# A change to a kernel

A Trainium2 kernel in raw Bass. Each change is traced through the code before it is run; then its result is given, and at the end why.

## The inputs

From the reference program:

~~~python
kernel_name = 'mk_hybrid_d1_jaxref_r8_07c625'
~~~

The reference program's inputs, by name, type and shape:

~~~text
L0_attn_a_x: float32 [16, 256, 128]
L0_attn_a_wq: float32 [128, 128]
L0_attn_a_wk: float32 [128, 128]
L0_attn_a_wv: float32 [128, 128]
L0_attn_b_w_q: float32 [16, 64, 128]
L0_attn_b_w_k: float32 [16, 64, 128]
L0_attn_b_w_v: float32 [16, 64, 128]
L0_attn_b_w_o: float32 [1024, 128]
L0_ffn_W1: float32 [8, 128, 512]
L0_ffn_b1: float32 [8, 512]
L0_ffn_W2: float32 [8, 512, 128]
L0_ffn_b2: float32 [8, 128]
L0_ffn_Wr: float32 [128, 8]
L0_ffn_br: float32 [8]
~~~

## The kernel

This version passes the check below. Parts that the changes do not touch are left out, as marked.

~~~python
from contextlib import ExitStack
import numpy as np
import concourse.bass as bass
from concourse import mybir
F32 = mybir.dt.float32
F32R = mybir.dt.float32r
BF16 = mybir.dt.bfloat16
I32 = mybir.dt.int32
ALU = mybir.AluOpType
ACT = mybir.ActivationFunctionType
AX = mybir.AxisListType
P = 128
NB, M, D = 16, 256, 128
TPB = M // P
NT = NB * TPB
H, DK = 16, 64
NPAIR = H // 2
E, F = 8, 512
FC = F // P
GROUPS = 2
GB = NB // GROUPS
GT = GB * TPB
NJ = GT + E - 1
NL = GROUPS * NJ
W1W = F + FC
W2W = FC * D + D
RING = 4
EPS = 1e-5
SCALE_A = float(1.0 / np.sqrt(np.float32(D)))
SCALE_B = float(1.0 / np.sqrt(np.float32(DK)))
MASKED, HIGHEST = -3.0e38, 3.4e38
YCHUNKS = ((0, 6), (6, 12), (12, 18), (18, NJ))
XCHUNKS = ((0, 4), (4, NJ))
C_ID, C_UP, C_ONE = 0, P, 2 * P
C_ZERO, C_MASK = 3 * P, 4 * P
C_E8 = 5 * P
C_SCAN = C_E8 + E
C_TILE = C_SCAN + E * GT
C_W = C_TILE + NJ * E
def one_pass(ap):
    return ap.bitcast(F32R)
def ds(i, n=1):
    return bass.ds(i, n)
def fixed(v):
    return isinstance(v, int)
def wait(eng, sem, value):
    if not fixed(value) or value > 0:
        eng.wait_ge(sem, value)
def turns(eng, body, first, last, n=2):
    assert first % n == 0 and last % n == 0
    with eng.Fori(first // n, last // n) as turn:
        for u in range(n):
            body(turn * n + u, u)
def peeled(body, first, last, n=2):
    for s in range(first, last):
        body(s, s % n)
def head_at(h):
    return h ^ 1
VT, VW = 8, M
def expert_steps(eng, step, first=0, beside=None):
    second, tail = NJ // RING * RING, NL // RING * RING
    peeled(step, first, 2 * RING, RING)
    turns(eng, step, 2 * RING, second, RING)
    peeled(step, second, second + RING, RING)
    turns(eng, step, second + RING, tail, RING)
    for s in range(tail, NL + 5):
        step(s, s % RING)
        if beside is not None and NL <= s < NL + 4:
            beside(s - NL)
def has(b, n=NB):
    return not fixed(b) or 0 <= b < n
def build(nc, x, wqk_a, wv_a, rope, w_q, w_k, wv_b, w_o, W1, b1t, W2, b2, Wr, br, cst, out):
    ctx = ExitStack()
    with ctx:
        def sb(name, shape, dt=F32):
            return ctx.enter_context(nc.sbuf_tensor(name, shape, dt))
        def sem(name):
            return ctx.enter_context(nc.semaphore(name))
        xs_dram = [nc.dram_tensor(f"xs_dram{g}", [P * NJ, D], F32, kind="Internal").ap() for g in range(GROUPS)]
        ys_dram = [nc.dram_tensor(f"ys_dram{g}", [P * NJ, D], F32, kind="Internal").ap() for g in range(GROUPS)]
        X = sb("X", [P, NT, D])
        CST = sb("CST", [P, C_W])
        ident = CST[:, C_ID:C_ID + P]
        upperb = sb("upperb", [P, P], BF16)
        onesb = sb("onesb", [P, P], BF16)
        half = sb("half", [P, TPB])
        WQK = sb("WQK", [P, 4, D])
        WVA = sb("WVA", [P, D])
        ROPE = sb("ROPE", [P, 2, 2 * M])
        QKh, QKl = (sb(n, [P, H, D]) for n in ("QKh", "QKl"))
        WVBh, WVBl = (sb(n, [P, H * DK]) for n in ("WVBh", "WVBl"))
        WO = sb("WO", [P, NPAIR, D])
        W1S = sb("W1S", [P, E, W1W])
        W2S = sb("W2S", [P, E, W2W])
        WRS = sb("WRS", [P, E])
        BRS = sb("BRS", [P, E])
        LN = {}
        for n in "AFB":
            LN[n] = {
                "stats": sb(f"stats{n}", [P, 2, TPB, 6]), "mv": sb(f"mv{n}", [P, 2, TPB, 2]),
                "var": sb(f"var{n}", [P, 2, TPB]), "rstd": sb(f"rstd{n}", [P, 2, TPB]),
                "out": LN["A"]["out"] if n == "B" else sb(f"ln{n}", [P, 2, TPB, D]),
                "s_stats": sem(f"ln{n}_stats"), "s_mv": sem(f"ln{n}_mv"), "s_var": sem(f"ln{n}_var"),
                "s_rstd": sem(f"ln{n}_rstd"), "s_out": sem(f"ln{n}_out"),
            }
        TOK = sb("TOK", [P, NT, D])
        XY = sb("XY", [P, NL, D])
        lent = XY[:, NJ:NL, :].rearrange("p j d -> p (j d)")
        xs1 = sb("xs1", [P, 2, D])
        w1b1 = sb("w1b1", [P, 2, W1W])
        xnT = sb("xnT", [P, 2, M])
        rot = w1b1[:, :, 0:2 * M]
        qks = lent[:, 4 * TPB * M:4 * TPB * M + 2 * M]
# ... lines 114 to 128 left out
        WQB = yT[0:DK, 0, :, :].rearrange("p a (c d) -> p (a c) d", c=2)
        WKB = yT[0:DK, 1, :, :].rearrange("p a (c d) -> p (a c) d", c=2)
        WVB = pb.rearrange("p a b -> p (a b)")[:, 0:H * DK]
        yflat = yT.rearrange("p a b m -> p (a b m)")
        w2b2 = yflat[:, 0:RING * W2W].rearrange("p (r w) -> p r w", r=RING)
        hT = yflat[:, RING * W2W:RING * W2W + 2 * F].rearrange("p (a c t) -> p a c t", a=2, c=FC)
        fT = sb("fT", [P, 2, M])
        LG = sb("LG", [P, NT, E])
        GATE = sb("GATE", [P, NT])
        POS = sb("POS", [P, NT], I32)
        TE = sb("TE", [P, NL], I32)
        r_mx = sb("r_mx", [P, GT])
        r_sh = sb("r_sh", [P, GT, E])
        r_ex = sb("r_ex", [P, GT, E])
        r_den = sb("r_den", [P, GT])
        r_eq = sb("r_eq", [P, GT, E])
# ... lines 145 to 161 left out
        PS = ctx.enter_context(nc.psum_tensor("PS", [P, 8, 512], F32))
        s_cst, s_x0, s_x1, s_wa, s_wb, s_wr, s_w1, s_w2, s_xs0 = (
            sem(n) for n in ("cst_in", "x_first_in", "x_rest_in", "w_attn_a_in", "w_attn_b_in", "w_router_in",
                             "w1_in", "w2_in", "xs_zeroed"))
        s_castb, s_zero = sem("consts_cast"), sem("zeros_set")
# ... lines 167 to 169 left out
             "out_ps", "x"))
        r_xT_ps, r_xT, r_tok, r_lg_ps, r_lg = (sem("r_" + n) for n in ("xT_ps", "xT", "tok", "lg_ps", "lg"))
        r_step, r_exp, r_pre_ps = (sem("r_" + n) for n in ("step", "exp", "pre_ps"))
        scattered = [sem(f"scattered{k}") for k in range(4)]
        gathered = [sem(f"gathered{k}") for k in range(4)]
        last_gathered = [sem(f"last_gathered{q}") for q in range(4)]
        xs_in = [[sem(f"xs_in{k}_{c}") for c in range(len(XCHUNKS))] for k in range(4)]
        ys_out = [sem(f"ys_out{k}") for k in range(4)]
        f_in, f_xT_ps, f_xT, f_w, f_h_ps, f_gelu, f_y_ps, f_y = (
            sem("f_" + n) for n in ("in", "xT_ps", "xT", "w", "h_ps", "gelu", "y_ps", "y"))
        b_qk_ps, b_qk, b_qkl, b_wv = (sem(n) for n in ("b_qk_ps", "b_qk", "b_qkl", "b_wv"))
        b_comb, b_xT_ps, b_xT, b_xl, b_v_ps, b_v, b_vl, b_out_ps, b_x = (
            sem("b_" + n) for n in ("comb", "xT_ps", "xT", "xl", "v_ps", "v", "vl", "out_ps", "x"))
        b_g_ps, b_g, b_gl, b_s_ps, b_nb, b_exp, b_rinv, b_p, b_pT_ps, b_pTh, b_pT, b_av, b_y = (
            sem("b_h" + n) for n in ("g_ps", "g", "gl", "s_ps", "nb", "exp", "rinv", "p", "pT_ps", "pTh", "pT", "av", "y"))
        dve_waited, pool_waited = sem("dve_waited"), sem("pool_waited")
        x_done, s_out = sem("x_done"), sem("out_stored")
        block = ctx.enter_context(nc.Block())
        @block.sync
        def _(sp):
            xv = x.rearrange("b (t p) d -> p (b t) d", p=P)
            sp.dma_start(CST[:, :], cst).then_inc(s_cst, 16)
            sp.dma_start(X[:, 0:4, :], xv[:, 0:4, :]).then_inc(s_x0, 16)
            sp.dma_start(WQK[:, :, :], wqk_a).then_inc(s_wa, 16)
            sp.dma_start(ROPE[:, :, :], rope).then_inc(s_wa, 16)
            sp.dma_start(WVA[:, :], wv_a).then_inc(s_wa, 16)
            sp.dma_start(WRS[:, :], Wr).then_inc(s_wr, 16)
            sp.dma_start(BRS[:, :], br.rearrange("(a e) -> a e", a=1).to_broadcast([P, E])).then_inc(s_wr, 16)
            sp.dma_start(X[:, 4:NT, :], xv[:, 4:NT, :]).then_inc(s_x1, 16)
            sp.wait_ge(s_zero, 1)
            for g in range(GROUPS):
                sp.dma_start(xs_dram[g].rearrange("(p j) d -> p j d", p=P), XY[:, 0:NJ, :]).then_inc(s_xs0, 16)
            sp.dma_start(W1S[:, :, 0:F], W1.rearrange("e d f -> d e f")).then_inc(s_w1, 16)
            sp.dma_start(W1S[:, :, F:W1W], b1t).then_inc(s_w1, 16)
            for c in range(FC):
                sp.dma_start(W2S[:, :, c * D:(c + 1) * D],
                             W2[:, c * P:(c + 1) * P, :].rearrange("e p d -> p e d")).then_inc(s_w2, 16)
            sp.dma_start(W2S[:, :, FC * D:W2W], b2.rearrange("(a e) d -> a e d", a=1).to_broadcast([P, E, D])
                         ).then_inc(s_w2, 16)
            sp.dma_start(WQB, w_q.rearrange("h k c -> k h c")).then_inc(s_wb, 16)
            sp.dma_start(WKB, w_k.rearrange("h k c -> k h c")).then_inc(s_wb, 16)
            sp.dma_start(WVB, wv_b).then_inc(s_wb, 16)
            sp.dma_start(WO[:, :, :], w_o.rearrange("(a p) d -> p a d", p=P)).then_inc(s_wb, 16)
            for k in range(4):
                g = k % GROUPS
                xsv = xs_dram[g].rearrange("(p j) d -> p j d", p=P)
                ysv = ys_dram[g].rearrange("(p j) d -> p j d", p=P)
                sp.wait_ge(scattered[k], 16 * GT)
                if k >= GROUPS:
                    sp.wait_ge(gathered[k - GROUPS], 16 * GT)
                for c, (j0, j1) in enumerate(XCHUNKS):
                    sp.dma_start(XY[:, g * NJ + j0:g * NJ + j1, :], xsv[:, j0:j1, :]).then_inc(xs_in[k][c], 16)
                if k % 2 == 1:
                    for kk in (k - 1, k):
                        gg = kk % GROUPS
                        yv = ys_dram[gg].rearrange("(p j) d -> p j d", p=P)
                        for j0, j1 in YCHUNKS:
                            sp.wait_ge(f_y, NJ * kk + j1)
                            sp.dma_start(yv[:, j0:j1, :], XY[:, gg * NJ + j0:gg * NJ + j1, :]).then_inc(ys_out[kk], 16)
            ov = out.rearrange("b (t p) d -> p (b t) d", p=P)
            for q in range(8):
                sp.wait_ge(x_done, q + 1)
                sp.dma_start(ov[:, 4 * q:4 * q + 4, :], X[:, 4 * q:4 * q + 4, :]).then_inc(s_out, 16)
            sp.wait_ge(s_out, 8 * 16)
        @block.gpsimd
        def _(pool):
            nc.gpsimd.memset(XY[:, 0:NJ, :], 0.0).then_inc(s_zero, 1)
            pool.wait_ge(s_castb, 1)
            def rstd(ln, n, slot):
                pool.wait_ge(ln["s_var"], n + 1)
                nc.gpsimd.tensor_tensor(ln["rstd"][:, slot, :], ln["var"][:, slot, :], half[:, :],
                                        ALU.pow).then_inc(ln["s_rstd"], 1)
            def scatter(k, t):
                tile = GT * (k % GROUPS) + t
                nc.gpsimd.indirect_dma_start(
                    out=xs_dram[k % GROUPS], out_offset=bass.IndirectOffsetOnAxis(ap=POS[:, tile:tile + 1], axis=0),
                    in_=TOK[:, tile, :], in_offset=None).then_inc(scattered[k], 16)
            def before_scatters(k):
                pool.wait_ge(r_step, STEPS * (k + 1))
                pool.wait_ge(r_tok, GB * (k + 1))
                if k < GROUPS:
                    pool.wait_ge(s_xs0, 32)
                else:
                    for c in range(len(XCHUNKS)):
                        pool.wait_ge(xs_in[k - GROUPS][c], 16)
            def gather(k, t):
                tile = GT * (k % GROUPS) + t
                nc.gpsimd.indirect_dma_start(
                    out=TOK[:, tile, :], out_offset=None, in_=ys_dram[k % GROUPS],
                    in_offset=bass.IndirectOffsetOnAxis(ap=POS[:, tile:tile + 1], axis=0)
                ).then_inc(gathered[k] if k < 3 else last_gathered[t // 4], 16)
            def attn_a(s, u):
                if has(s):
                    rstd(LN["A"], s, u)
                if has(s - 4):
                    rstd(LN["F"], s - 4, u)
                b = s - 1
                if has(b):
                    pool.wait_ge(a_qks, b + 1)
                    wait(pool, a_rope, b)
                    if fixed(b) and b == 0:
                        pool.wait_ge(s_wa, 48)
                    nc.gpsimd.tensor_tensor(rot[:, 1, :], qks[:, :], ROPE[:, 1, :], ALU.mult).then_inc(a_sin, 1)
            peeled(attn_a, 0, 8)
            turns(pool, attn_a, 8, 14)
# ... lines 275 to 277 left out
                    before_scatters(0)
                for t in range(3 * (s - 14), min(3 * (s - 13), GT)):
                    scatter(0, t)
            before_scatters(1)
            for t in range(GT):
                scatter(1, t)
            pool.wait_ge(ys_out[0], 16 * len(YCHUNKS))
            for t in range(GT):
                gather(0, t)
            def attn_b(s, u, more=None):
                hb, fb = s - 1, s - 2
                for h in range(H):
                    b, hh = (hb, h - 2) if h >= 2 else (fb, h - 2 + H)
                    if has(b):
                        pool.wait_ge(b_rinv, b * H + (hh + 1))
                        pool.sem_inc(pool_waited)
                        nc.gpsimd.tensor_scalar(pb[:, hh % 4, 0:P], pb[:, hh % 4, 0:P], rib[:, hh % 4, 0:1], 1.0,
                                                ALU.mult, ALU.mult)
                        nc.gpsimd.tensor_scalar(pb[:, hh % 4, P:3 * P], pb[:, hh % 4, P:3 * P], rib[:, hh % 4, 1:2],
                                                1.0, ALU.mult, ALU.mult).then_inc(b_p, 1)
                    if h == 12 and has(fb):
                        rstd(LN["F"], fb + NB, u)
                    if h == 6 and has(s):
                        rstd(LN["B"], s, u)
                    if more is not None:
                        more(h)
            def gather1(h):
                if h == 0:
                    pool.wait_ge(ys_out[1], 16 * len(YCHUNKS))
                gather(1, h)
            def scatter2(h):
                if h == 0:
                    before_scatters(2)
                scatter(2, h)
            attn_b(0, 0)
            attn_b(1, 1, gather1)
            peeled(attn_b, 2, 4)
            turns(pool, attn_b, 4, 10)
            attn_b(10, 0)
            attn_b(11, 1, scatter2)
            turns(pool, attn_b, 12, 16)
            peeled(attn_b, 16, 18)
            before_scatters(3)
            for t in range(GT):
                scatter(3, t)
            for k in (2, 3):
                pool.wait_ge(ys_out[k], 16 * len(YCHUNKS))
                for t in range(GT):
                    gather(k, t)
        @block.scalar
        def _(act):
            def router_copies(n, tile, slot, bank):
                act.wait_ge(LN["F"]["s_out"], n + 1)
                nc.scalar.copy(TOK[:, ds(tile, TPB), :], LN["F"]["out"][:, slot, :, :]).then_inc(r_tok, 1)
                act.wait_ge(r_xT_ps, n + 1)
                wait(act, r_lg_ps, n - 1)
                nc.scalar.copy(fT[:, slot, :], PS[:, bank, 0:M]).then_inc(r_xT, 1)
            def attn_a(s, u):
                v = (u + 1) % 2
                b = s - 1
                if has(b):
                    act.wait_ge(a_xT_ps, b + 1)
                    wait(act, a_v_ps, b - 1)
                    nc.scalar.copy(xnT[:, v, :], PS[:, 4, 0:M]).then_inc(a_xT, 1)
                b = s - 5
                if has(b):
                    router_copies(b, TPB * b, v, 7)
                b = s - 3
                if has(b):
                    act.wait_ge(a_pT_ps, b + 1)
                    wait(act, a_out_ps, b - 1)
                    nc.scalar.copy(pTa[:, v, :, :], PS[:, 3, :].rearrange("p (t m) -> p t m", t=TPB)).then_inc(a_pT, 1)
                b = s - 1
                if has(b):
                    act.wait_ge(a_qk_ps, b + 1)
                    wait(act, a_sin, b)
                    nc.scalar.copy(qks[:, :], PS[:, 1, :]).then_inc(a_qks, 1)
                b = s - 2
                if has(b):
                    act.wait_ge(a_nb, b + 1)
                    wait(act, a_pT_ps, b - 1)
                    wait(act, a_rinv, b - 1)
                    for i in range(TPB):
                        last = nc.scalar.activation(pa[:, u, i, :], PS[:, 2, i * M:(i + 1) * M], ACT.Exp,
                                                    bias=nba[:, u, i:i + 1], scale=SCALE_A,
                                                    accum_out=rsa[:, u, i:i + 1])
                    last.then_inc(a_exp, 1)
                b = s - 1
                if has(b):
                    act.wait_ge(a_v_ps, b + 1)
                    wait(act, a_out_ps, b - 1)
                    nc.scalar.copy(va[:, v, :, :], PS[:, 5, 0:TPB * D].rearrange("p (t d) -> p t d", t=TPB)).then_inc(a_v, 1)
            def route(k):
                act.wait_ge(r_step, STEPS * k + SHIFT_STEP)
                nc.scalar.activation(r_ex[:, :, :], r_sh[:, :, :], ACT.Exp).then_inc(r_exp, 1)
            def experts(layer):
                n0 = NL * layer
                def ring(j):
                    return n0 if fixed(j) and j < 2 else n0 + (j - 1)
                def step(s, u):
                    w, v = u % 2, (u + 1) % 2
                    j = s - 2
                    if has(j, NL):
                        act.wait_ge(f_xT_ps, n0 + (j + 1))
                        wait(act, f_h_ps, ring(j))
                        nc.scalar.copy(xsT[:, w, :], PS[:, 2 + w, 0:P]).then_inc(f_xT, 1)
                    j = s - 3
                    if has(j, NL):
                        act.wait_ge(f_h_ps, n0 + (j + 1))
                        wait(act, f_y_ps, ring(j))
                        for c in range(FC):
                            last = nc.scalar.activation(hT[:, v, c, :], PS[:, v, c * P:(c + 1) * P], ACT.Gelu,
                                                        bias=w1b1[:, v, F + c:F + c + 1])
                        last.then_inc(f_gelu, 1)
                route(GROUPS * layer + 1)
                expert_steps(act, step, 0, first_quarter if layer == 0 else None)
            def first_quarter(i):
                attn_b(0, 0, 4 * i, 4 * i + 4)
            def qk_parts(q):
                act.wait_ge(b_qk_ps, q + 1)
                nc.scalar.copy(one_pass(QKh[:, 4 * q:4 * q + 4, :]),
                               PS[:, q % 2, :].rearrange("p (h d) -> p h d", h=4)).then_inc(b_qk, 1)
            def attn_b(s, u, h0=0, h1=H):
                hb, fb, v = s - 1, s - 2, (u + 1) % 2
                for h in range(h0, h1):
                    if h % 2 == 0:
                        b, hh = (hb, h - 5) if h >= 5 else (fb, h - 5 + H)
                        if has(b):
                            pair = hh // 2
                            act.wait_ge(b_av, b * H + (hh + 1))
                            if pair == 0:
                                wait(act, b_out_ps, b - 1)
                            nc.scalar.copy(yT[:, v if b is hb else u, pair, :],
                                                  PS[:, 7, 0:M]).then_inc(b_y, 1)
                    if has(hb):
                        cnt = hb * H + h
                        act.wait_ge(b_g_ps, cnt + 1)
                        wait(act, b_s_ps, cnt - 1)
                        nc.scalar.copy(one_pass(gh[:, h % 2, :]), PS[:, 4 + h % 2, P:M])
                        nc.scalar.copy(g0[:, h % 2, :], PS[:, 4 + h % 2, 0:P]).then_inc(b_g, 1)
                        if h < VT:
                            act.wait_ge(b_v_ps, hb * VT + (h + 1))
                            if h == 0:
                                wait(act, b_av, (hb - 1) * H)
                            to = (one_pass(vh[:, v, :]), v1[:, v, :])[h % 2]
                            nc.scalar.copy(to[:, h // 2 * VW:(h // 2 + 1) * VW], PS[:, 4 + h % 2, M:2 * M]
                                           ).then_inc(b_v, 1)
                    if h == 12 and has(s):
                        act.wait_ge(b_xT_ps, s + 1)
                        wait(act, b_s_ps, (s - 1) * H)
                        nc.scalar.copy(one_pass(xh[:, u, :]), PS[:, 4, M:2 * M])
                        nc.scalar.copy(xnT[:, u, :], PS[:, 4, M:2 * M]).then_inc(b_xT, 1)
                    b, hh = (hb, h - 3) if h >= 3 else (fb, h - 3 + H)
                    if has(b):
                        cnt = b * H + hh
                        act.wait_ge(b_pT_ps, cnt + 1)
                        wait(act, b_av, cnt - 1)
                        nc.scalar.copy(one_pass(pTh[:, hh % 2, :]), PS[:, 2 + hh % 2, 0:M]).then_inc(b_pTh, 1)
                    b, hh = (hb, h - 1) if h >= 1 else (fb, H - 1)
                    if has(b):
                        cnt = b * H + hh
                        act.wait_ge(b_nb, cnt + 1)
                        wait(act, b_pT_ps, cnt - 3)
                        wait(act, b_rinv, cnt - 3)
                        r = hh % 4
                        nc.scalar.activation(pb[:, r, 0:P], PS[:, hh % 2, 0:P], ACT.Exp, bias=nbb[:, r, 0:1],
                                             scale=-1.0, accum_out=rsb[:, r, 0:1])
                        nc.scalar.activation(pb[:, r, P:3 * P], PS[:, hh % 2, P:3 * P], ACT.Exp, bias=nbb[:, r, 1:2],
                                             scale=-1.0, accum_out=rsb[:, r, 1:2]).then_inc(b_exp, 1)
                    if h == 14 and has(fb):
                        router_copies(fb + NB, TPB * fb, u, 6)
# ... lines 449 to 453 left out
                attn_a(s, s % 2)
                if s >= NB + 1:
                    qk_parts(s - (NB + 1))
            act.wait_ge(s_wb, 64)
            nc.scalar.copy(one_pass(WVBh[:, :]), WVB).then_inc(b_wv, 1)
            experts(0)
            act.wait_ge(ys_out[1], 16 * len(YCHUNKS))
            peeled(attn_b, 1, 4)
            turns(act, attn_b, 4, 10)
            route(2)
            turns(act, attn_b, 10, 16)
            peeled(attn_b, 16, 18)
            experts(1)
        @block.vector
        def _(dve):
# ... lines 469 to 471 left out
            nc.vector.memset(half[:, :], -0.5).then_inc(s_castb, 1)
            def bn_stats(ln, n, tile, slot):
                dve.sem_inc(dve_waited)
                for i in range(TPB):
                    last = nc.vector.bn_stats(ln["stats"][:, slot, i, :], X[:, ds(tile + i), :])
                last.then_inc(ln["s_stats"], 1)
            def bn_aggr(ln, n, slot):
                dve.wait_ge(ln["s_stats"], n + 1)
                dve.sem_inc(dve_waited)
                for i in range(TPB):
                    last = nc.vector.bn_aggr(ln["mv"][:, slot, i, :], ln["stats"][:, slot, i, :])
                last.then_inc(ln["s_mv"], 1)
            def norm_var(ln, n, slot):
                dve.wait_ge(ln["s_mv"], n + 1)
                nc.vector.tensor_scalar(ln["var"][:, slot, :], ln["mv"][:, slot, :, 1], EPS, None,
                                        ALU.add).then_inc(ln["s_var"], 1)
            def norm_stats(ln, n, tile, slot):
                bn_stats(ln, n, tile, slot)
                bn_aggr(ln, n, slot)
                norm_var(ln, n, slot)
            def norm_apply(ln, n, tile, slot):
                dve.wait_ge(ln["s_rstd"], n + 1)
                for i in range(TPB):
                    last = nc.vector.tensor_scalar(ln["out"][:, slot, i, :], X[:, ds(tile + i), :],
                                                   ln["mv"][:, slot, i, 0:1], ln["rstd"][:, slot, i:i + 1],
                                                   ALU.subtract, ALU.mult)
                last.then_inc(ln["s_out"], 1)
            def logits(n, tile, bank):
                dve.wait_ge(r_lg_ps, n + 1)
                nc.vector.tensor_tensor(LG[:, ds(tile, TPB), :],
                                        PS[:, bank, M:M + TPB * E].rearrange("p (t e) -> p t e", t=TPB),
                                        BRS[:, None, :].to_broadcast([P, TPB, E]), ALU.add).then_inc(r_lg, 1)
            def attn_a(s, u):
                v = (u + 1) % 2
# ... lines 506 to 522 left out
                if has(b):
                    dve.wait_ge(a_x, b + 1)
                    wait(dve, r_tok, b - 1)
                    norm_stats(LN["F"], b, TPB * b, u)
                b = s - 3
# ... lines 528 to 543 left out
                if has(b):
# ... lines 545 to 548 left out
                    dve.wait_ge(a_max, b + 1)
                    nc.vector.tensor_scalar(nba[:, u, :], mxa[:, u, :], -SCALE_A, None, ALU.mult).then_inc(a_nb, 1)
                b = s - 1
                if has(b):
# ... lines 553 to 558 left out
                if has(b):
                    if fixed(b) and b == 0:
                        dve.wait_ge(s_wr, 32)
                    logits(b, TPB * b, 7)
            def route(k, between=None):
                g = k % GROUPS
                t0 = g * GT
                lg = LG[:, t0:t0 + GT, :]
                done = [STEPS * k]
                def then(ins):
                    done[0] += 1
                    ins.then_inc(r_step, 1)
                    if between is not None and done[0] % PACE == 0:
                        n = done[0] % STEPS // PACE
                        between((n if n else PACED) - 1)
                    dve.wait_ge(r_step, done[0])
                def over_e(ap):
                    return ap.unsqueeze(2).to_broadcast([P, GT, E])
                dve.wait_ge(r_lg, GB * (k + 1))
                then(nc.vector.reduce_max(r_mx[:, :], lg, AX.X))
                then(nc.vector.tensor_tensor(r_sh[:, :, :], lg, over_e(r_mx[:, :]), ALU.subtract))
# ... lines 580 to 624 left out
            def experts(layer):
                n0 = NL * layer
                def ring(j):
                    return n0 if fixed(j) and j < 2 else n0 + (j - 1)
                def step(s, u):
                    v, w, r = (u + 1) % 2, u % 2, u % RING
                    if has(s - 2, NL):
                        e = dve.value_load(TE[0:1, ds(s - 2)], min_val=0, max_val=E - 1)
                    j = s - 5
                    if has(j, NL):
                        n = n0 + j
                        dve.wait_ge(f_y_ps, n + 1)
                        nc.vector.tensor_tensor(XY[:, ds(j), :], PS[:, 6 + v, 0:D],
                                                w2b2[:, (u - 5) % RING, FC * D:W2W], ALU.add).then_inc(f_y, 1)
                    j = s - 2
                    if has(j, NL):
                        n = n0 + j
                        if fixed(j) and j == 0 and layer == 0:
                            dve.wait_ge(s_w1, 32)
                            dve.wait_ge(s_w2, 16 * (FC + 1))
                            dve.wait_ge(b_qk_ps, 4)
                        wait(dve, f_h_ps, ring(j))
                        wait(dve, f_gelu, ring(j))
                        nc.vector.tensor_copy(w1b1[:, w, :], W1S[:, ds(e), :])
                        wait(dve, f_y, n0 if fixed(j) and j < RING else n0 + (j - (RING - 1)))
                        nc.vector.tensor_copy(w2b2[:, (u - 2) % RING, :], W2S[:, ds(e), :]).then_inc(f_w, 1)
                    j = s
                    if has(j, NL):
                        for kk in range(GROUPS):
                            for c, (j0, _) in enumerate(XCHUNKS):
                                if fixed(j) and j == (kk * NJ if kk else j0):
                                    dve.wait_ge(xs_in[GROUPS * layer + kk][c], 16)
                        wait(dve, f_xT_ps, ring(j))
                        nc.vector.tensor_copy(xs1[:, w, :], XY[:, ds(j), :]).then_inc(f_in, 1)
                route(GROUPS * layer + 1, lambda i: step(i, i % RING))
                expert_steps(dve, step, PACED, first_quarter if layer == 0 else None)
            def first_quarter(i):
                attn_b(0, 0, 4 * i, 4 * i + 4)
            def qk_parts(q):
                dve.wait_ge(b_qk, q + 1)
                nc.vector.tensor_tensor(one_pass(QKl[:, 4 * q:4 * q + 4, :]),
                                        PS[:, q % 2, :].rearrange("p (h d) -> p h d", h=4),
                                        QKh[:, 4 * q:4 * q + 4, :], ALU.subtract).then_inc(b_qkl, 1)
            def combine(tile, s_inc):
                for i in range(TPB):
                    last = nc.vector.scalar_tensor_tensor(
                        out=X[:, ds(tile + i), :], in0=TOK[:, ds(tile + i), :], scalar=GATE[:, ds(tile + i)],
                        in1=X[:, ds(tile + i), :], op0=ALU.mult, op1=ALU.add)
                if s_inc is not None:
                    last.then_inc(s_inc, 1)
            def attn_b(s, u, h0=0, h1=H):
                hb, fb, v = s - 1, s - 2, (u + 1) % 2
                for h in range(h0, h1):
# ... lines 678 to 714 left out
                    if h == 9 and has(fb):
                        dve.wait_ge(b_out_ps, fb + 1)
                        nc.vector.tensor_tensor(X[:, ds(TPB * fb, TPB), :],
                                                PS[:, 6, 0:TPB * D].rearrange("p (t d) -> p t d", t=TPB),
                                                X[:, ds(TPB * fb, TPB), :], ALU.add).then_inc(b_x, 1)
                    if h == 10 and has(fb):
                        dve.wait_ge(b_x, fb + 1)
                        dve.wait_ge(r_tok, fb + (NB - 1))
                        bn_stats(LN["F"], fb + NB, TPB * fb, u)
                    if h == 11 and has(fb):
# ... lines 725 to 727 left out
                    if h == 13 and has(fb):
                        norm_apply(LN["F"], fb + NB, TPB * fb, u)
                    if h == 15 and has(fb):
                        logits(fb + NB, TPB * fb, 6)
                    if h == 3 and has(s):
                        if fixed(s) and s in (0, GB):
                            dve.wait_ge(gathered[s // GB], 16 * GT)
                        combine(TPB * s, b_comb)
                    if h == 4 and has(s):
                        dve.wait_ge(b_comb, s + 1)
                        wait(dve, b_xT_ps, s - 1)
                        bn_stats(LN["B"], s, TPB * s, u)
                    if h == 5 and has(s):
# ... lines 741 to 754 left out
                attn_a(s, s % 2)
                if s >= NB + 1:
                    qk_parts(s - (NB + 1))
            experts(0)
            dve.wait_ge(b_wv, 1)
            nc.vector.tensor_tensor(one_pass(WVBl[:, :]), WVB, WVBh[:, :], ALU.subtract).then_inc(b_qkl, 1)
            dve.wait_ge(ys_out[1], 16 * len(YCHUNKS))
            peeled(attn_b, 1, 4)
            turns(dve, attn_b, 4, 8)
            peeled(attn_b, 8, 10)
            route(2)
            turns(dve, attn_b, 10, 16)
            peeled(attn_b, 16, 18)
            experts(1)
            dve.wait_ge(gathered[2], 16 * GT)
            for q in range(8):
                if q >= 4:
                    dve.wait_ge(last_gathered[q - 4], 64)
                for b in range(2):
                    combine(4 * q + TPB * b, x_done if b == 1 else None)
        @block.tensor
        def _(pe):
            mm, tr = nc.tensor.matmul, nc.tensor.transpose
            def split(ps, lhs, rhs):
                mm(ps, one_pass(lhs[0]), one_pass(rhs[0]), start=True, stop=False)
                mm(ps, one_pass(lhs[0]), one_pass(rhs[1]), start=False, stop=False)
                return mm(ps, one_pass(lhs[1]), one_pass(rhs[0]), start=False, stop=True)
            def router_T(n, slot, bank):
                pe.wait_ge(LN["F"]["s_out"], n + 1)
                for i in range(TPB):
                    last = tr(PS[:, bank, i * P:(i + 1) * P], LN["F"]["out"][:, slot, i, :], ident)
                last.then_inc(r_xT_ps, 1)
            def router(n, slot, bank):
                pe.wait_ge(r_xT, n + 1)
                for i in range(TPB):
                    last = mm(PS[:, bank, M + i * E:M + (i + 1) * E], fT[:, slot, i * P:(i + 1) * P], WRS[:, :],
                              start=True, stop=True)
                last.then_inc(r_lg_ps, 1)
            def attn_a(s, u):
                v = (u + 1) % 2
                b = s - 1
                if has(b):
                    pe.wait_ge(LN["A"]["s_out"], b + 1)
                    wait(pe, a_xT, b)
                    for i in range(TPB):
# ... lines 800 to 856 left out
            def route(k):
                bank = ROUTE_BANKS[k]
                pe.wait_ge(r_step, STEPS * k + HOT_STEP)
                if k == 2:
                    pe.wait_ge(r_lg, GB * (k + 1))
                hot = r_hot[:, :, :].rearrange("p e t -> p (e t)")
                mm(PS[:, bank, 0:E * GT], upperb[:, :], hot, start=True, stop=True)
                mm(PS[:, bank, E * GT:2 * E * GT], onesb[:, :], hot, start=True, stop=True).then_inc(r_pre_ps, 1)
                if k % GROUPS == 0:
                    pe.wait_ge(r_step, STEPS * k + READ_STEP)
            def experts(layer):
                n0 = NL * layer
                def ring(j):
                    return n0 if fixed(j) and j < 2 else n0 + (j - 1)
                def step(s, u):
                    v, w, r = (u + 1) % 2, u % 2, u % RING
                    j = s - 1
                    if has(j, NL):
                        n = n0 + j
                        pe.wait_ge(f_in, n + 1)
                        wait(pe, f_xT, ring(j))
                        tr(PS[:, 2 + v, 0:P], xs1[:, v, :], ident).then_inc(f_xT_ps, 1)
                    j = s - 3
                    if has(j, NL):
                        n = n0 + j
                        pe.wait_ge(f_xT, n + 1)
                        pe.wait_ge(f_w, n + 1)
                        wait(pe, f_gelu, ring(j))
                        for c in range(FC):
                            last = mm(PS[:, v, c * P:(c + 1) * P], w1b1[:, v, c * P:(c + 1) * P], xsT[:, v, :],
                                      start=True, stop=True)
                        last.then_inc(f_h_ps, 1)
                    j = s - 4
                    if has(j, NL):
                        n = n0 + j
                        pe.wait_ge(f_gelu, n + 1)
                        wait(pe, f_y, ring(j))
                        for c in range(FC):
                            last = mm(PS[:, 6 + w, 0:D], hT[:, w, c, :], w2b2[:, r, c * D:(c + 1) * D],
                                      start=c == 0, stop=c == FC - 1)
                        last.then_inc(f_y_ps, 1)
                route(GROUPS * layer + 1)
                expert_steps(pe, step, 0, first_quarter if layer == 0 else None)
            def first_quarter(i):
                attn_b(0, 0, 4 * i, 4 * i + 4)
# ... lines 902 to 911 left out
            def attn_b(s, u, h0=0, h1=H):
                hb, fb, v = s - 1, s - 2, (u + 1) % 2
                def scores(b, hh, slot):
                    cnt = b * H + hh
                    pe.wait_ge(b_g, cnt + 1)
# ... lines 917 to 922 left out
                def transposes(b, hh):
                    cnt = b * H + hh
                    pe.wait_ge(b_p, cnt + 1)
                    wait(pe, b_pT, cnt - 1)
                    for c in range(3):
                        last = tr(PS[:, 2 + hh % 2, c * P:(c + 1) * P], pb[:, hh % 4, c * P:(c + 1) * P], ident)
                    last.then_inc(b_pT_ps, 1)
                def product(b, hh, slot):
                    cnt = b * H + hh
                    pe.wait_ge(b_pT, cnt + 1)
# ... lines 933 to 945 left out
                for h in range(h0, h1):
# ... lines 947 to 964 left out
                    if h == 12 and has(s):
                        pe.wait_ge(LN["B"]["s_out"], s + 1)
                        for i in range(TPB):
                            last = tr(PS[:, 4, M + i * P:M + (i + 1) * P], LN["B"]["out"][:, u, i, :], ident)
# ... lines 969 to 1011 left out
            experts(0)
            pe.wait_ge(f_y, 2 * NJ)
            pe.wait_ge(b_qkl, 5)
            peeled(attn_b, 1, 4)
# ... lines 1016 to 1020 left out
STEPS, SHIFT_STEP, HOT_STEP, READ_STEP = 28, 2, 6, 9
ROUTE_BANKS = (7, 5, 6, 5)
PACE = 4
PACED = STEPS // PACE
_OUT = (NB, M, D)
def tables():
    i = np.arange(D // 2, dtype=np.float32)
    theta = np.power(np.float32(10000.0), (np.float32(-2.0) * (i - np.float32(1.0)) / np.float32(D)).astype(np.float32))
    ang = (np.arange(M, dtype=np.float32)[:, None] * theta[None, :].astype(np.float32)).astype(np.float32)
    cos, sin = np.cos(ang).T, np.sin(ang).T
    rope = np.zeros((P, 2, 2, M), np.float32)
    rope[0::2, 0], rope[1::2, 0] = cos[:, None, :], cos[:, None, :]
    rope[0::2, 1], rope[1::2, 1] = sin[:, None, :], -sin[:, None, :]
    cst = np.zeros((P, C_W), np.float32)
    r = np.arange(P)
    cst[:, C_ID:C_ID + P] = np.eye(P)
    cst[:, C_UP:C_UP + P] = r[:, None] < r[None, :]
    cst[:, C_ONE:C_ONE + P] = 1.0
    cst[:, C_ZERO:C_ZERO + P] = 0.0
    cst[:, C_MASK:C_MASK + P] = np.where(r[:, None] < r[None, :], MASKED, 0.0)
    cst[:, C_E8:C_E8 + E] = E - np.arange(E)
    cst[:, C_SCAN:C_SCAN + E * GT] = (np.arange(E * GT) % GT != 0)
    cst[:, C_TILE:C_TILE + NJ * E] = np.arange(NJ * E) // E
    return rope.reshape(P, 2, 2 * M), cst
def kernel(**inputs):
    import concourse.bacc as _bacc
    from concourse.bass_utils import run_bass_kernel_spmd as _run
    a = {n.replace("L0_", ""): np.asarray(v) for n, v in inputs.items()}
    swap = np.arange(D) ^ 1
    wq, wk = a["attn_a_wq"].T, a["attn_a_wk"].T
    rope, cst = tables()
    arrays = {
        "x": a["attn_a_x"],
        "wqk_a": np.stack([wq, wq[:, swap], wk, wk[:, swap]], axis=1),
        "wv_a": a["attn_a_wv"].T,
        "rope": rope,
        "w_q": a["attn_b_w_q"],
        "w_k": a["attn_b_w_k"],
        "wv_b": a["attn_b_w_v"].reshape(H * DK, D).T,
# ... lines 1060 to 1070 left out
    args = [nc.dram_tensor(n, v.shape, mybir.dt.from_np(v.dtype), kind="ExternalInput").ap()
            for n, v in arrays.items()]
    out = nc.dram_tensor("out_dram", _OUT, F32, kind="ExternalOutput").ap()
# ... lines 1074 to 1077 left out
~~~

## The check

Each version is built for the chip and then run in the instruction-level simulator with its race detector on. The run must end, and the outputs must be finite and agree with the reference within bounds. A version can fail by a data race, a semaphore race, a deadlock, NaN or inf, wrong values, a read of memory that it has not written, or a refusal by the build. The simulator fills memory that was never written with NaN and refuses most reads of bytes that still belong to an earlier tile. The race detector takes semaphore waits and drains, with what follows from them, as order. Queue order serves between TensorE's matmuls and transposes, except in the row-tile case below; on another engine it does not order a compute instruction's write after an earlier compute instruction's read, whatever the distance. It also counts as data races, when nothing orders them, two engines on one PSUM bank and 32-partition quadrant, reads included; two matmuls from different row tiles of one tiling mode into one bank and quadrant; and two Pool instructions in which different Q7 cores both read or both write the same 16 partitions, the cores being counted from each operand's start partition. A wait on an engine's compute instruction covers its earlier compute instructions. Most reads of SBUF or PSUM bytes last written under another tensor's name are refused, padding included.

## Change 1, to the kernel above

~~~diff
--- before.py
+++ after.py
@@ -22,6 +22,8 @@
 GT = GB * TPB
 NJ = GT + E - 1
 NL = GROUPS * NJ
+DI = D + 1
+NONE = GT * P
 W1W = F + FC
 W2W = FC * D + D
 RING = 4
@@ -29,7 +31,7 @@
 SCALE_A = float(1.0 / np.sqrt(np.float32(D)))
 SCALE_B = float(1.0 / np.sqrt(np.float32(DK)))
 MASKED, HIGHEST = -3.0e38, 3.4e38
-YCHUNKS = ((0, 6), (6, 12), (12, 18), (18, NJ))
+LENT = 20
 XCHUNKS = ((0, 4), (4, NJ))
 C_ID, C_UP, C_ONE = 0, P, 2 * P
 C_ZERO, C_MASK = 3 * P, 4 * P
@@ -69,15 +71,15 @@
             beside(s - NL)
 def has(b, n=NB):
     return not fixed(b) or 0 <= b < n
-def build(nc, x, wqk_a, wv_a, rope, w_q, w_k, wv_b, w_o, W1, b1t, W2, b2, Wr, br, cst, out):
+def build(nc, ids, x, wqk_a, wv_a, rope, w_q, w_k, wv_b, w_o, W1, b1t, W2, b2, Wr, br, cst, out):
     ctx = ExitStack()
     with ctx:
         def sb(name, shape, dt=F32):
             return ctx.enter_context(nc.sbuf_tensor(name, shape, dt))
         def sem(name):
             return ctx.enter_context(nc.semaphore(name))
-        xs_dram = [nc.dram_tensor(f"xs_dram{g}", [P * NJ, D], F32, kind="Internal").ap() for g in range(GROUPS)]
-        ys_dram = [nc.dram_tensor(f"ys_dram{g}", [P * NJ, D], F32, kind="Internal").ap() for g in range(GROUPS)]
+        xs_dram = [nc.dram_tensor(f"xs_dram{k}", [P * NJ, DI], F32, kind="Internal").ap() for k in range(4)]
+        yt_dram = [nc.dram_tensor(f"yt_dram{k}", [NONE + 1, D], F32, kind="Internal").ap() for k in range(4)]
         X = sb("X", [P, NT, D])
         CST = sb("CST", [P, C_W])
         ident = CST[:, C_ID:C_ID + P]
@@ -103,8 +105,8 @@
                 "s_stats": sem(f"ln{n}_stats"), "s_mv": sem(f"ln{n}_mv"), "s_var": sem(f"ln{n}_var"),
                 "s_rstd": sem(f"ln{n}_rstd"), "s_out": sem(f"ln{n}_out"),
             }
-        TOK = sb("TOK", [P, NT, D])
-        XY = sb("XY", [P, NL, D])
+        TOK = sb("TOK", [P, NT, DI])
+        XY = sb("XY", [P, NL, DI])
         lent = XY[:, NJ:NL, :].rearrange("p j d -> p (j d)")
         xs1 = sb("xs1", [P, 2, D])
         w1b1 = sb("w1b1", [P, 2, W1W])
@@ -173,8 +175,9 @@
         scattered = [sem(f"scattered{k}") for k in range(4)]
         gathered = [sem(f"gathered{k}") for k in range(4)]
         last_gathered = [sem(f"last_gathered{q}") for q in range(4)]
+        s_ids = sem("numbers_in")
         xs_in = [[sem(f"xs_in{k}_{c}") for c in range(len(XCHUNKS))] for k in range(4)]
-        ys_out = [sem(f"ys_out{k}") for k in range(4)]
+        returned, lent_returned = [sem(f"returned{k}") for k in range(4)], sem("lent_returned")
         f_in, f_xT_ps, f_xT, f_w, f_h_ps, f_gelu, f_y_ps, f_y = (
             sem("f_" + n) for n in ("in", "xT_ps", "xT", "w", "h_ps", "gelu", "y_ps", "y"))
         b_qk_ps, b_qk, b_qkl, b_wv = (sem(n) for n in ("b_qk_ps", "b_qk", "b_qkl", "b_wv"))
@@ -196,9 +199,12 @@
             sp.dma_start(WRS[:, :], Wr).then_inc(s_wr, 16)
             sp.dma_start(BRS[:, :], br.rearrange("(a e) -> a e", a=1).to_broadcast([P, E])).then_inc(s_wr, 16)
             sp.dma_start(X[:, 4:NT, :], xv[:, 4:NT, :]).then_inc(s_x1, 16)
+            sp.dma_start(TOK[:, :, D:DI].bitcast(I32), ids[:, 0:NT].unsqueeze(2)).then_inc(s_ids, 16)
+            sp.dma_start(XY[:, 0:NJ, D:DI].bitcast(I32), ids[:, NT:NT + NJ].unsqueeze(2)).then_inc(s_ids, 16)
             sp.wait_ge(s_zero, 1)
-            for g in range(GROUPS):
-                sp.dma_start(xs_dram[g].rearrange("(p j) d -> p j d", p=P), XY[:, 0:NJ, :]).then_inc(s_xs0, 16)
+            sp.wait_ge(s_ids, 32)
+            for k in range(4):
+                sp.dma_start(xs_dram[k].rearrange("(p j) d -> p j d", p=P), XY[:, 0:NJ, :]).then_inc(s_xs0, 16)
             sp.dma_start(W1S[:, :, 0:F], W1.rearrange("e d f -> d e f")).then_inc(s_w1, 16)
             sp.dma_start(W1S[:, :, F:W1W], b1t).then_inc(s_w1, 16)
             for c in range(FC):
@@ -212,20 +218,21 @@
             sp.dma_start(WO[:, :, :], w_o.rearrange("(a p) d -> p a d", p=P)).then_inc(s_wb, 16)
             for k in range(4):
                 g = k % GROUPS
-                xsv = xs_dram[g].rearrange("(p j) d -> p j d", p=P)
-                ysv = ys_dram[g].rearrange("(p j) d -> p j d", p=P)
+                xsv = xs_dram[k].rearrange("(p j) d -> p j d", p=P)
                 sp.wait_ge(scattered[k], 16 * GT)
-                if k >= GROUPS:
-                    sp.wait_ge(gathered[k - GROUPS], 16 * GT)
                 for c, (j0, j1) in enumerate(XCHUNKS):
                     sp.dma_start(XY[:, g * NJ + j0:g * NJ + j1, :], xsv[:, j0:j1, :]).then_inc(xs_in[k][c], 16)
                 if k % 2 == 1:
                     for kk in (k - 1, k):
-                        gg = kk % GROUPS
-                        yv = ys_dram[gg].rearrange("(p j) d -> p j d", p=P)
-                        for j0, j1 in YCHUNKS:
-                            sp.wait_ge(f_y, NJ * kk + j1)
-                            sp.dma_start(yv[:, j0:j1, :], XY[:, gg * NJ + j0:gg * NJ + j1, :]).then_inc(ys_out[kk], 16)
+                        sp.wait_ge(returned[kk], 16 * (NJ - LENT if kk == 1 else NJ))
+                        if kk == 1:
+                            sp.wait_ge(lent_returned, 16 * LENT)
+                        ytv = yt_dram[kk][0:NONE, :].rearrange("(t p) d -> p t d", p=P)
+                        t0 = GT * (kk % GROUPS)
+                        for q in range(4) if kk == 3 else (0,):
+                            a, b = (4 * q, 4 * q + 4) if kk == 3 else (0, GT)
+                            sp.dma_start(TOK[:, t0 + a:t0 + b, 0:D], ytv[:, a:b, :]).then_inc(
+                                last_gathered[q] if kk == 3 else gathered[kk], 16)
             ov = out.rearrange("b (t p) d -> p (b t) d", p=P)
             for q in range(8):
                 sp.wait_ge(x_done, q + 1)
@@ -233,7 +240,7 @@
             sp.wait_ge(s_out, 8 * 16)
         @block.gpsimd
         def _(pool):
-            nc.gpsimd.memset(XY[:, 0:NJ, :], 0.0).then_inc(s_zero, 1)
+            nc.gpsimd.memset(XY[:, 0:NJ, 0:D], 0.0).then_inc(s_zero, 1)
             pool.wait_ge(s_castb, 1)
             def rstd(ln, n, slot):
                 pool.wait_ge(ln["s_var"], n + 1)
@@ -242,22 +249,21 @@
             def scatter(k, t):
                 tile = GT * (k % GROUPS) + t
                 nc.gpsimd.indirect_dma_start(
-                    out=xs_dram[k % GROUPS], out_offset=bass.IndirectOffsetOnAxis(ap=POS[:, tile:tile + 1], axis=0),
+                    out=xs_dram[k], out_offset=bass.IndirectOffsetOnAxis(ap=POS[:, tile:tile + 1], axis=0),
                     in_=TOK[:, tile, :], in_offset=None).then_inc(scattered[k], 16)
             def before_scatters(k):
                 pool.wait_ge(r_step, STEPS * (k + 1))
                 pool.wait_ge(r_tok, GB * (k + 1))
-                if k < GROUPS:
-                    pool.wait_ge(s_xs0, 32)
-                else:
-                    for c in range(len(XCHUNKS)):
-                        pool.wait_ge(xs_in[k - GROUPS][c], 16)
-            def gather(k, t):
-                tile = GT * (k % GROUPS) + t
-                nc.gpsimd.indirect_dma_start(
-                    out=TOK[:, tile, :], out_offset=None, in_=ys_dram[k % GROUPS],
-                    in_offset=bass.IndirectOffsetOnAxis(ap=POS[:, tile:tile + 1], axis=0)
-                ).then_inc(gathered[k] if k < 3 else last_gathered[t // 4], 16)
+                pool.wait_ge(s_xs0, 64)
+            def give_back(k):
+                for j in range(NJ):
+                    tile = NJ * (k % GROUPS) + j
+                    pool.wait_ge(f_y, NJ * k + j + 1)
+                    nc.gpsimd.indirect_dma_start(
+                        out=yt_dram[k],
+                        out_offset=bass.IndirectOffsetOnAxis(ap=XY[:, tile, D:DI].bitcast(I32), axis=0),
+                        in_=XY[:, tile, 0:D], in_offset=None).then_inc(
+                            lent_returned if k == 1 and j < LENT else returned[k], 16)
             def attn_a(s, u):
                 if has(s):
                     rstd(LN["A"], s, u)
@@ -281,9 +287,8 @@
             before_scatters(1)
             for t in range(GT):
                 scatter(1, t)
-            pool.wait_ge(ys_out[0], 16 * len(YCHUNKS))
-            for t in range(GT):
-                gather(0, t)
+            give_back(0)
+            give_back(1)
             def attn_b(s, u, more=None):
                 hb, fb = s - 1, s - 2
                 for h in range(H):
@@ -301,17 +306,12 @@
                         rstd(LN["B"], s, u)
                     if more is not None:
                         more(h)
-            def gather1(h):
-                if h == 0:
-                    pool.wait_ge(ys_out[1], 16 * len(YCHUNKS))
-                gather(1, h)
             def scatter2(h):
                 if h == 0:
                     before_scatters(2)
                 scatter(2, h)
             attn_b(0, 0)
-            attn_b(1, 1, gather1)
-            peeled(attn_b, 2, 4)
+            peeled(attn_b, 1, 4)
             turns(pool, attn_b, 4, 10)
             attn_b(10, 0)
             attn_b(11, 1, scatter2)
@@ -320,15 +320,13 @@
             before_scatters(3)
             for t in range(GT):
                 scatter(3, t)
-            for k in (2, 3):
-                pool.wait_ge(ys_out[k], 16 * len(YCHUNKS))
-                for t in range(GT):
-                    gather(k, t)
+            give_back(2)
+            give_back(3)
         @block.scalar
         def _(act):
             def router_copies(n, tile, slot, bank):
                 act.wait_ge(LN["F"]["s_out"], n + 1)
-                nc.scalar.copy(TOK[:, ds(tile, TPB), :], LN["F"]["out"][:, slot, :, :]).then_inc(r_tok, 1)
+                nc.scalar.copy(TOK[:, ds(tile, TPB), 0:D], LN["F"]["out"][:, slot, :, :]).then_inc(r_tok, 1)
                 act.wait_ge(r_xT_ps, n + 1)
                 wait(act, r_lg_ps, n - 1)
                 nc.scalar.copy(fT[:, slot, :], PS[:, bank, 0:M]).then_inc(r_xT, 1)
@@ -457,7 +455,7 @@
             act.wait_ge(s_wb, 64)
             nc.scalar.copy(one_pass(WVBh[:, :]), WVB).then_inc(b_wv, 1)
             experts(0)
-            act.wait_ge(ys_out[1], 16 * len(YCHUNKS))
+            act.wait_ge(lent_returned, 16 * LENT)
             peeled(attn_b, 1, 4)
             turns(act, attn_b, 4, 10)
             route(2)
@@ -634,7 +632,7 @@
                     if has(j, NL):
                         n = n0 + j
                         dve.wait_ge(f_y_ps, n + 1)
-                        nc.vector.tensor_tensor(XY[:, ds(j), :], PS[:, 6 + v, 0:D],
+                        nc.vector.tensor_tensor(XY[:, ds(j), 0:D], PS[:, 6 + v, 0:D],
                                                 w2b2[:, (u - 5) % RING, FC * D:W2W], ALU.add).then_inc(f_y, 1)
                     j = s - 2
                     if has(j, NL):
@@ -655,7 +653,7 @@
                                 if fixed(j) and j == (kk * NJ if kk else j0):
                                     dve.wait_ge(xs_in[GROUPS * layer + kk][c], 16)
                         wait(dve, f_xT_ps, ring(j))
-                        nc.vector.tensor_copy(xs1[:, w, :], XY[:, ds(j), :]).then_inc(f_in, 1)
+                        nc.vector.tensor_copy(xs1[:, w, :], XY[:, ds(j), 0:D]).then_inc(f_in, 1)
                 route(GROUPS * layer + 1, lambda i: step(i, i % RING))
                 expert_steps(dve, step, PACED, first_quarter if layer == 0 else None)
             def first_quarter(i):
@@ -668,7 +666,7 @@
             def combine(tile, s_inc):
                 for i in range(TPB):
                     last = nc.vector.scalar_tensor_tensor(
-                        out=X[:, ds(tile + i), :], in0=TOK[:, ds(tile + i), :], scalar=GATE[:, ds(tile + i)],
+                        out=X[:, ds(tile + i), :], in0=TOK[:, ds(tile + i), 0:D], scalar=GATE[:, ds(tile + i)],
                         in1=X[:, ds(tile + i), :], op0=ALU.mult, op1=ALU.add)
                 if s_inc is not None:
                     last.then_inc(s_inc, 1)
@@ -731,7 +729,7 @@
                         logits(fb + NB, TPB * fb, 6)
                     if h == 3 and has(s):
                         if fixed(s) and s in (0, GB):
-                            dve.wait_ge(gathered[s // GB], 16 * GT)
+                            dve.wait_ge(gathered[s // GB], 16)
                         combine(TPB * s, b_comb)
                     if h == 4 and has(s):
                         dve.wait_ge(b_comb, s + 1)
@@ -758,7 +756,7 @@
             experts(0)
             dve.wait_ge(b_wv, 1)
             nc.vector.tensor_tensor(one_pass(WVBl[:, :]), WVB, WVBh[:, :], ALU.subtract).then_inc(b_qkl, 1)
-            dve.wait_ge(ys_out[1], 16 * len(YCHUNKS))
+            dve.wait_ge(lent_returned, 16 * LENT)
             peeled(attn_b, 1, 4)
             turns(dve, attn_b, 4, 8)
             peeled(attn_b, 8, 10)
@@ -766,10 +764,10 @@
             turns(dve, attn_b, 10, 16)
             peeled(attn_b, 16, 18)
             experts(1)
-            dve.wait_ge(gathered[2], 16 * GT)
+            dve.wait_ge(gathered[2], 16)
             for q in range(8):
                 if q >= 4:
-                    dve.wait_ge(last_gathered[q - 4], 64)
+                    dve.wait_ge(last_gathered[q - 4], 16)
                 for b in range(2):
                     combine(4 * q + TPB * b, x_done if b == 1 else None)
         @block.tensor
@@ -1049,7 +1047,10 @@
     swap = np.arange(D) ^ 1
     wq, wk = a["attn_a_wq"].T, a["attn_a_wk"].T
     rope, cst = tables()
+    ids = np.full((P, NT + NJ), NONE, np.int32)
+    ids[:, 0:NT] = (np.arange(NT) % GT * P)[None, :] + np.arange(P)[:, None]
     arrays = {
+        "ids": ids,
         "x": a["attn_a_x"],
         "wqk_a": np.stack([wq, wq[:, swap], wk, wk[:, swap]], axis=1),
         "wv_a": a["attn_a_wv"].T,
~~~

### Trace

1. Diff inventory, in order.
 - DI=129, NONE=2048 and LENT=20 are added; YCHUNKS is dropped.
 - `build` takes `ids`. There are four `xs_dram` of [2944,129] and four `yt_dram` of [2049,128].
 - TOK becomes [P,32,129] and XY becomes [P,46,129]; `lent` follows XY.
 - New semaphores are s_ids, returned[4] and lent_returned; ys_out is gone.
 - SP loads ids into column 128 of TOK and XY, fills four xs_dram (s_xs0 to 64), and loads returned rows into TOK by plain DMA.
 - Pool narrows its memset, scatters rows of 129, and replaces the gathers by `give_back(k)`. `give_back(0)` and `give_back(1)` stand before `attn_b(0, 0)`; 2 and 3 stand at the end.
 - ACT and DVE slice 0:D and wait on lent_returned at 320, and DVE uses new gathered thresholds.
 - `kernel` builds `ids`.

2. Who writes the id columns before they are read? The memset covers columns 0:128 and the ids DMA covers column 128, so their bytes are disjoint. SP waits `s_zero` 1 and `s_ids` 32 before the four fills. Pool scatters after s_xs0 reaches 64, which is later than both ids loads. `router_copies` writes TOK only in 0:D. Every byte of a scattered row is therefore written.

3. Are the numbers right? For tile t in a group, id = t*128+p, at most 15*128+127 = 2047. Padding holds 2048 and yt_dram has 2049 rows, so it is in bounds. The id passes through F32 tensors only by DMA with matching dtypes and is read back with `.bitcast(I32)`. SP reads `yt_dram[kk][0:NONE]` as "(t p) d", the inverse map. All 2048 token rows are returned, so none of those rows stays unwritten.

4. Does lent still cover the borrowed views? `qks` ends at 4*2*256+512 = 2560 elements. Twenty rows of 129 make 2580, so tiles 23..42 cover it. ACT and DVE wait lent_returned 16*20 = 320, which only j<20 of k=1 feed. The full count 320 closes it. The remaining three tiles feed returned[1]: 16*3, and SP waits 16*(23-20) = 48. The counts agree.

5. Reuse of XY and TOK. xs_in[0] overwrites XY tiles 0..22 after scattered[0]; those scatters followed s_xs0 64, so the fills had finished reading. For k=2, SP has already waited returned[0], so the give-back reads of those tiles are complete. For k=3 it has waited returned[1] and lent_returned. The TOK load for kk=0 follows scattered[0]. gathered[k] receives one DMA of 16 for k=0..2, and last_gathered[q] receives 16 each; DVE waits 16. These close.

6. Could the padding rows conflict? Several partitions of one tile, and several tiles, may send row 2048. The Trainium skill's DMA page says duplicate destinations in one indirect DMA keep one writer's data, and that row is never read, so the values survive. Whether the detector reports two unordered DMAs on that same DRAM row depends on whether it resolves actual rows. The old scatters had distinct rows, so they do not settle this. It remains a possible race.

7. Now the Pool order. Before the change it ran gather(0), `attn_b(0, 0)`, then `attn_b(1, 1, gather1)`, where the wait for layer 0's second group sat after `attn_b(0, 0)`. Now `give_back(1)` comes first. Its last trip is j=22: `pool.wait_ge(f_y, NJ * k + j + 1)` = 23+22+1 = 46. Pool cannot reach `attn_b(0, 0)` until f_y is 46. Question: who produces 46, and does that engine need Pool's attn_b(0) first?

8. DVE increments f_y with `j = s - 5`: first trip s=5 gives f_y 1, s=27 gives f_y 23, and the last, j=45, is at s=50. `expert_steps` has tail = 46//4*4 = 44 and runs s=44..50. After steps 46, 47, 48 and 49 it calls beside(0..3), which is `attn_b(0, 0, 4*i, 4*i+4)`. All of heads 0..15 of attn_b(0) thus run on DVE before step 50. At the end of step 49 f_y is 45.

9. What does attn_b(0) require? At h==3 DVE waits gathered[0] 16. That is reachable: give_back(0) needs only f_y 23, and SP issues the kk=0 load before waiting for kk=1. At h==4 there is bn_stats for LN["B"], and at h==5 the block continues in omitted lines. `norm_apply` opens with `dve.wait_ge(ln["s_rstd"], n + 1)`, here LN["B"] s_rstd >= 1. That increment is issued only by Pool, in `attn_b` at `if h == 6 and has(s): rstd(LN["B"], s, u)`, with s=0 inside `attn_b(0, 0)`, behind f_y 46.

10. Where is DVE's norm_apply for B? Its line is left out. PE at `h == 12 and has(s)` waits `LN["B"]["s_out"]` s+1, in PE's own first_quarter(3) at s=49, and ACT at h==12 waits b_xT_ps 1. The printed rstd at h 6 and consumption at h 12 of the same s place norm_apply between them, in beside(1..3), before DVE step 50. Only a placement in DVE's attn_b(1) would avoid the cycle, and the has(s) chain at h 3, 4, 5 speaks against it.

11. The resulting cycle: DVE in attn_b(0) waits LN["B"] s_rstd 1; Pool in give_back(1), j=22, waits f_y 46; f_y 46 comes from DVE step 50, behind that wait. Pool's preceding trips finish: j=21 needs f_y 45, reached at s=49. No other engine increments either semaphore. SP sits at returned[1] (needs 48, has 32), and PE and ACT stall at h==12. DVE's queue order keeps step 50 behind.

12. Weighing. The layout, numbering and completion counts trace correctly. The padding-row race is possible only if duplicate rows are tracked. The wait cycle does not depend on timing, given norm_apply at its evident place. The forecast is a hang near the end of the first experts phase, with a race report as the lesser alternative.

Verdict before the run: it deadlocks (chance of passing: 6 in 100).

### Result

The version was refused by the build.

~~~text
ValueError: Your last dimension for TOK ap.ap=[[4128, 128], [129, 32]] isn't contiguous! This results in O(n) DMAs for 1 element each. Fix or silence with `dma_start(..., allow_slow_non_contiguous=True)` or `with nc.allow_non_contiguous_dma(reason=...)`, which add [1, 1] padding
  line 1075, in kernel: build(nc, *args, out)
  line 191, in build: @block.sync
  line 202, in _: sp.dma_start(TOK[:, :, D:DI].bitcast(I32), ids[:, 0:NT].unsqueeze(2)).then_inc(s_ids, 16)
~~~

## Trying a fix

The message concerns the first `ids` load, line 202: `[4128, 128], [129, 32]` means 128 partitions of 32*129 words, then 32 elements 129 words apart. Selecting `D:DI` set this off; the next load, into `XY`, has the same shape of fault. A repair needs contiguous DMA rows and a strided engine copy. `POS` and `TE` can stage the numbers without more SBUF, before routing likely fills them. Two faults the trace raised are mended too. Step 11: Pool must reach `attn_b(0, 0)` before waiting for `f_y` 46; it needs only `give_back(0)` first, since DVE's own h 3 needs `gathered[0]`. Step 6: padding rows all name 2048, against the Trainium skill's DMA page, which asks for unique indices; `P * NJ` spare rows supply them.

~~~diff
--- before.py
+++ after.py
@@ -80,5 +80,5 @@
             return ctx.enter_context(nc.semaphore(name))
         xs_dram = [nc.dram_tensor(f"xs_dram{k}", [P * NJ, DI], F32, kind="Internal").ap() for k in range(4)]
-        yt_dram = [nc.dram_tensor(f"yt_dram{k}", [NONE + 1, D], F32, kind="Internal").ap() for k in range(4)]
+        yt_dram = [nc.dram_tensor(f"yt_dram{k}", [NONE + P * NJ, D], F32, kind="Internal").ap() for k in range(4)]
         X = sb("X", [P, NT, D])
         CST = sb("CST", [P, C_W])
@@ -200,6 +200,6 @@
             sp.dma_start(BRS[:, :], br.rearrange("(a e) -> a e", a=1).to_broadcast([P, E])).then_inc(s_wr, 16)
             sp.dma_start(X[:, 4:NT, :], xv[:, 4:NT, :]).then_inc(s_x1, 16)
-            sp.dma_start(TOK[:, :, D:DI].bitcast(I32), ids[:, 0:NT].unsqueeze(2)).then_inc(s_ids, 16)
-            sp.dma_start(XY[:, 0:NJ, D:DI].bitcast(I32), ids[:, NT:NT + NJ].unsqueeze(2)).then_inc(s_ids, 16)
+            sp.dma_start(POS[:, :], ids[:, 0:NT]).then_inc(s_ids, 16)
+            sp.dma_start(TE[:, 0:NJ], ids[:, NT:NT + NJ]).then_inc(s_ids, 16)
             sp.wait_ge(s_zero, 1)
             sp.wait_ge(s_ids, 32)
@@ -241,5 +241,8 @@
         @block.gpsimd
         def _(pool):
-            nc.gpsimd.memset(XY[:, 0:NJ, 0:D], 0.0).then_inc(s_zero, 1)
+            nc.gpsimd.memset(XY[:, 0:NJ, 0:D], 0.0)
+            pool.wait_ge(s_ids, 32)
+            nc.gpsimd.tensor_copy(TOK[:, :, D:DI].bitcast(I32), POS[:, :].unsqueeze(2))
+            nc.gpsimd.tensor_copy(XY[:, 0:NJ, D:DI].bitcast(I32), TE[:, 0:NJ].unsqueeze(2)).then_inc(s_zero, 1)
             pool.wait_ge(s_castb, 1)
             def rstd(ln, n, slot):
@@ -289,5 +292,4 @@
                 scatter(1, t)
             give_back(0)
-            give_back(1)
             def attn_b(s, u, more=None):
                 hb, fb = s - 1, s - 2
@@ -312,4 +314,5 @@
                 scatter(2, h)
             attn_b(0, 0)
+            give_back(1)
             peeled(attn_b, 1, 4)
             turns(pool, attn_b, 4, 10)
@@ -1049,4 +1052,5 @@
     rope, cst = tables()
     ids = np.full((P, NT + NJ), NONE, np.int32)
+    ids[:, NT:] += np.arange(P * NJ, dtype=np.int32).reshape(P, NJ)
     ids[:, 0:NT] = (np.arange(NT) % GT * P)[None, :] + np.arange(P)[:, None]
     arrays = {
~~~

Both number loads now have unit steps. Pool's copies precede `s_zero` and every `s_rstd` that DVE awaits, so later routing writes to `POS` and `TE` are ordered after them. The largest number, 2048+2943 = 4991, is exact in fp32 and in bounds. Pool's layer norm now precedes `give_back(1)`, which opens the cycle. Left-out lines remain the risk: an early use of `POS`, `TE` or `TOK`, or views that assumed 128-wide rows. Passing is somewhat more likely than not. Chance of passing: 64 in 100.

The patched version passed the check.

The run confirms that the patched version builds and passes, though it was not run on a chip. It tested the hunks together, so neither the wait cycle nor the need for separate padding rows is proven. That staging in `POS` and `TE` is safe rested on left-out lines. The refusal is cured. The staging copies are one repair, not the only one as "A repair needs" has it: the message also offers `allow_slow_non_contiguous=True`, which keeps the DMA of single elements. Given up: the early trips of `give_back(1)` now wait behind `attn_b(0, 0)`. SP's `sp.wait_ge(s_ids, 32)` is redundant now, since `s_zero` follows Pool's same wait, and could go.

## Why change 1 failed

The message gives the deciding rule: in a raw Bass kernel like this one, the build refuses a DMA whose last dimension is not contiguous unless that is allowed explicitly. The Trainium skill's page "DMA: Bandwidth & Descriptors" gives the cost, one descriptor per element. Before the change, the printed DMAs on `TOK` and `XY` moved whole rows of D elements, so their last dimension had step 1. A compute operand may step along its partition, so an engine copy can fill the column.

On a chip. The build refuses this version, so no program exists and nothing reaches a chip.

The trace in hindsight. The gap opens at step 2, whose sentences hold. "The memset covers columns 0:128 and the ids DMA covers column 128, so their bytes are disjoint" tested only who writes the bytes. The bytes are indeed disjoint; what was missed is whether the build accepts a DMA of one column of a wider row. The forecast in step 12 and the verdict are false for this version: they weigh a hang or a race report, never a refusal by the build.

Steps 7 to 11 name a wait cycle that this build never reached. It rests on the place of `norm_apply` for LN["B"] in an omitted line, so it is likely, not shown. The counts in step 11 also hold only if DVE stalls in beside(3). A `norm_apply` in beside(1) or beside(2), which step 10 allows, would leave f_y at 43 or 44, so Pool would stop at j=20 or j=21 with returned[1] at 0 or 16. The patched version does not have the cycle: `attn_b(0, 0)` stands between `give_back(0)` and `give_back(1)`, so Pool has needed only f_y 23 when it reaches that layer norm.

The padding row shared in step 6 is gone too: each padding row has its own number from NONE up, and `yt_dram` has NONE + P * NJ rows. No run shows whether the check would have objected to the shared one.

To carry over. When a change adds or alters a DMA, write out its access patterns with size-1 dimensions dropped, as the message prints them. If the last dimension that remains beside the partition dimension has a step above 1, as when one column of several wider rows is moved, the builder refuses the DMA in a raw Bass kernel like this one unless it is allowed explicitly, whatever the data flow.
